# A change to a kernel

A Trainium2 kernel in raw Bass. Each change is traced through the code before it is run; then its result is given, and at the end why.

## The inputs

The reference program's inputs, by name, type and shape:

~~~text
x: float32 [128, 32, 256]
ctx_1024: float32 [128, 257, 256]
L0_xattn_Wq: float32 [256, 256]
L0_xattn_bq: float32 [256]
L0_xattn_Wk: float32 [256, 256]
L0_xattn_bk: float32 [256]
L0_xattn_Wv: float32 [256, 256]
L0_xattn_bv: float32 [256]
L0_xattn_Wo: float32 [256, 256]
L0_xattn_bo: float32 [256]
L0_attn_w_Q: float32 [256, 256]
L0_attn_w_K: float32 [256, 256]
L0_attn_w_V: float32 [256, 256]
L0_ffn_router_w: float32 [8, 256]
L0_ffn_w_gate: float32 [8, 512, 256]
L0_ffn_w_up: float32 [8, 512, 256]
L0_ffn_w_down: float32 [8, 256, 512]
L1_xattn_Wq: float32 [256, 256]
L1_xattn_Wo: float32 [256, 256]
L1_attn_W_qkv: float32 [256, 3072]
L1_attn_W_out: float32 [1024, 256]
L1_ffn_weight: float32 [256, 256]
~~~

## The kernel

This version passes the check below. Parts that the changes do not touch are left out, as marked.

~~~python
from contextlib import ExitStack
import numpy as np
import concourse.bass as bass
from concourse import mybir
F32 = mybir.dt.float32
F32R = mybir.dt.float32r
BF16 = mybir.dt.bfloat16
U32 = mybir.dt.uint32
ALU = mybir.AluOpType
ACT = mybir.ActivationFunctionType
AX_X = mybir.AxisListType.X
P = 128
B, T, D = 128, 32, 256
S = 257
S_EVEN = S + 1
KD = D // P
H = 16
# ... lines 18 to 20 left out
SB = -(-S // 32)
SP = SB * 32
# ... lines 23 to 25 left out
XD = D // H
HG = 4
E, HID = 8, 512
# ... lines 29 to 37 left out
CROSS = ("x0", "x1")
SELF = ("s0", "s1")
class Count:
    def __init__(self, nc, stack, name, events, by=1):
        self.sem, self.name, self.by = stack.enter_context(nc.semaphore(name)), name, by
# ... lines 43 to 45 left out
    def at(self, *event):
        assert self.events[self.raised] == event, (self.name, self.events[self.raised], event)
        self.raised += 1
        return self.sem, self.by
class Engine:
    def __init__(self, do):
        self.do, self.seen = do, {}
    def wait_ge(self, count, *event):
        value = count.value[event]
        if self.seen.get(count.name, 0) < value:
            self.do.wait_ge(count.sem, value)
            self.seen[count.name] = value
# ... lines 58 to 63 left out
        before, self.emptied[slot] = self.emptied[slot], (count, *event)
# ... lines 65 to 68 left out
class Signals:
    def __init__(self, nc, stack):
        def count(name, events, by=1):
            return Count(nc, stack, name, events, by)
        def cross(*ranges, tags=CROSS):
            return grid(tags, *ranges)
# ... lines 75 to 78 left out
        for tag, names in (("x0", "qkvo"), ("s0", "qkv"), ("moe", ("router",)), ("x1", "qo"),
                           ("s1", ("qkv0", "qkv1", "qkv2", "out"))):
            for n in names:
                self.w_in[tag, n] = count(f"w_in_{tag}_{n}", [(i,) for i in range(pieces_of(tag, n))], 16)
        pieces = [(tag, n, i) for tag, n in self.w_in if n != "o" for i in range(pieces_of(tag, n))]
        self.w_hi, self.w_lo = count("w_hi", pieces), count("w_lo", pieces)
        self.ln_stats = count("ln_stats", grid(STAGES, s, range(GPS)))
        self.ln_aggr = count("ln_aggr", grid(STAGES, s, range(GPS)))
        self.ln_var = count("ln_var", grid(STAGES, s))
        self.ln_rstd = count("ln_rstd", grid(STAGES, s))
        self.ln_xn = count("ln_xn", grid(STAGES, s))
        self.ln_T = count("ln_T", grid(STAGES, s, k))
        self.xT_hi, self.xT_lo = (count("xT_" + n, grid(STAGES, s, k)) for n in ("hi", "lo"))
        self.pad, self.bq = count("pad", cross()), count("bq", [()])
        self.ctx_in = [count(f"ctx_in{i}", cross(g[i::2]), 16) for i in range(2)]
# ... lines 94 to 107 stand in the diff
        self.s_qT_ps, self.s_kT_ps = (count(f"s_{n}T_ps", grid(s, k)) for n in "qk")
        self.s_v_ps, self.s_x0 = count("s_v_ps", grid(g)), count("s_x0", grid(g))
        half = range(F1 // 512)
        self.s_v = count("s_v", [("s0", n, 0) for n in g] + grid(("s1",), g, half))
        self.s_score, self.s_max, self.s_shift, self.s_exp, self.s_probT, self.s_sum, self.s_inv, self.s_pv, self.s_out = (
            count("s_" + n, grid(SELF, g)) for n in ("score", "max", "shift", "exp", "probT", "sum", "inv", "pv", "out"))
        self.logit_ps, self.logitT, self.logit_T, self.logit = (
            count(n, grid(s)) for n in ("logit_ps", "logitT", "logit_T", "logit"))
        self.route = count("route", grid(range(13)))
        self.route_exp, self.route_top, self.route_which, self.share = (
            count(n, [()]) for n in ("route_exp", "route_top", "route_which", "share"))
        self.e_in = [count(f"e_in_{n}", grid(range(E)), 16) for n in ("gate", "up", "down")]
        self.e_hi, self.e_lo = ([count(f"e_{h}_{n}", grid(range(E))) for n in ("gate", "up", "down")] for h in ("hi", "lo"))
        n, h = range(E * SG), range(KH)
        self.gate_ps, self.up_ps, self.silu, self.hid32, self.hid_hi, self.hid_lo = (
            count(name, grid(n, h)) for name in ("gate_ps", "up_ps", "silu", "hid32", "hid_hi", "hid_lo"))
# ... lines 124 to 137 left out
def grid(*ranges):
    out = [()]
    for r in ranges:
        out = [(*head, x) for head in out for x in r]
    return out
# ... lines 143 to 147 left out
    steps = []
# ... lines 149 to 160 left out
class Weight(Split):
# ... lines 162 to 166 left out
        self.columns = int(np.prod(shape[1:])) // len(stages)
    def load(self, sp):
        for i, stage in enumerate(self.stages):
            sp.do.dma_start(stage[:, 0:self.columns], self.dram[:, i * self.columns:(i + 1) * self.columns]).then_inc(
                *self.s.w_in[self.tag, self.name].at(i))
    def split_hi(self, act):
        for i, stage in enumerate(self.stages):
            c = slice(i * self.columns, (i + 1) * self.columns)
            act.wait_ge(self.s.w_in[self.tag, self.name], len(self.stages) - 1)
            act.do.activation(self.hi[:, c], stage[:, 0:self.columns], ACT.Copy).then_inc(*self.s.w_hi.at(self.tag, self.name, i))
    def split_lo(self, dve):
        for i, stage in enumerate(self.stages):
# ... lines 179 to 181 left out
            dve.do.tensor_tensor(self.lo[:, c], stage[:, 0:self.columns], self.hi[:, c].bitcast(F32), ALU.subtract).then_inc(
# ... lines 183 to 189 left out
class LayerNorm:
# ... lines 191 to 226 left out
    def at(self, t, i, k):
        return t[:, k, :] if t.shape[2] == GPS * P else t[:, k, i * GPS * P:(i + 1) * GPS * P]
    def keep_hi(self, act, i, k, ring, dest=None):
        act.wait_ge(self.s.ln_T, self.tag, i, k)
        act.do.activation(self.at((dest or self.dest).hi, i, k), ring["xT", i, k][:, :], ACT.Copy).then_inc(
# ... lines 232 to 241 left out
class CrossAttention:
    def __init__(self, nc, stack, s, tag, X, ctx, consts, mats, biases, first):
        self.s, self.tag, self.X, self.ctx, self.consts, self.biases, self.first = s, tag, X, ctx, consts, biases, first
        def sb(name, shape, dt=F32):
            return stack.enter_context(nc.sbuf_tensor(f"{name}_{tag}", shape, dt))
        def split(name, shape):
            return Split(nc, stack, f"{name}_{tag}", shape)
        self.xT = split("xT", [P, KD, GPS * P])
        self.ln = LayerNorm(nc, stack, s, tag, X, consts, self.xT)
        self.q = [sb(f"q{i}", [P, KD, BPS, 2, T]) for i in range(2)]
# ... lines 252 to 262 stand in the diff
        self.attn = [sb(f"attn{i}", [P, HG, BPG, T]) for i in range(2)]
        self.v_is_k = "v" not in mats
        self.matrices = [n for n in "qkv" if n in mats]
        self.w = {n: Weight(nc, stack, s, tag, n, mats[n], [sb(f"w_in_{n}", [P, KD * D])]) for n in self.matrices}
# ... lines 267 to 276 stand in the diff
            self.w[n].load(sp)
        sp.do.dma_start(self.w_out[:, :, :], self.w_out_dram).then_inc(*s.w_in[tag, "o"].at(0))
        def load_ctx(g):
            if g >= 2:
# ... lines 281 to 317 stand in the diff
        s, tag, w, banks = self.s, self.tag, self.w, self.banks
        def project_q(n, m):
            bank, emptied = banks.take(("q", n, m), s.q, tag, n, m, 1)
            self.ln.await_turned(pe, n)
# ... lines 322 to 337 left out
        def project_v(b, j):
# ... lines 339 to 345 left out
            split_product(pe, bank[:, 0:SP], lambda k: w["v"].part(k, j * P, (j + 1) * P),
                          lambda k: self.ctxT[b % 3].pair(lambda t: t[:, k, :]), KD).then_inc(*s.v_ps.at(b, j))
        def scores(b):
            pe.wait_ge(s.k, tag, b, KD - 1)
            pe.wait_ge(s.q, tag, b // BPS, KD - 1, 1)
            if b:
                pe.wait_ge(s.exp, tag, b - 1, HG - 1)
            for r in range(HG):
                rows = slice(r * T, (r + 1) * T)
                for m in range(KD):
                    q = self.q[b // BPS % 2][rows, m, slot(b), :, :].rearrange("p x q -> p (x q)")
                    ins = pe.do.matmul(self.ps[m * 2 * T:(m + 1) * 2 * T, r, 0:S], q, self.kT[b % 3][rows, m, 0:S],
# ... lines 358 to 371 stand in the diff
            pe.wait_ge(s.weighed, tag, p)
            if emptied:
                pe.wait_ge(*emptied)
            pe.do.transpose(bank[:, 0:P], self.weighed[p % 2][:, :], self.consts["ident"][:, :]).then_inc(*s.weighed_T.at(tag, p))
        def project_out(a):
            out = [banks.take(("o", 2 * a + c), s.x_out, tag, 2 * a + c) for c in range(2)]
            pe.wait_ge(s.attn, tag, 4 * a + 3)
# ... lines 379 to 382 left out
            for r in range(HG):
                for c, (bank, _) in enumerate(out):
                    rows = slice(c * 2 * T, (c + 1) * 2 * T)
                    ins = pe.do.matmul(bank[:, 0:D], self.attn[a % 2][rows, r, :, :].rearrange("p k q -> p (k q)"),
# ... lines 387 to 418 left out
    def scalar(self, act):
        s, tag, banks = self.s, self.tag, self.banks
        def q(n, m):
# ... lines 422 to 426 left out
            for x in range(2):
                act.do.activation(self.q[n % 2][:, m, :, x, :], banks["q", n, m][:, :].rearrange("p (s q) -> p s q", q=T),
                                  ACT.Identity, bias=self.bq[:, m, x:x + 1] if self.biases else 0.0,
                                  scale=self.consts["pair_scale"][:, x:x + 1]).then_inc(*s.q.at(tag, n, m, x))
        def ctx_hi(b):
# ... lines 432 to 435 left out
            act.do.activation(self.ctxT[b % 3].hi[:, :, 0:S], self.ctx_in[g % 2][:, :, j, :], ACT.Copy).then_inc(
                *s.ctx_hi.at(tag, b))
        def k(b):
            n = SP if self.v_is_k else S
# ... lines 440 to 446 stand in the diff
                if self.biases:
                    act.do.activation(out, src, ACT.Identity, bias=self.biases["k"][:, m:m + 1]).then_inc(*s.k.at(tag, b, m))
# ... lines 449 to 468 stand in the diff
        for piece in range(KD):
            self.ln.keep_hi(act, 0, piece, banks)
        for b in range(3):
            ctx_hi(b)
        for m in range(KD):
            q(0, m)
        k(0)
# ... lines 476 to 483 stand in the diff
                exponentials(i)
            if i + 2 < B:
                k(i + 2)
# ... lines 487 to 491 left out
    def vector(self, dve):
        s, tag, banks = self.s, self.tag, self.banks
        def find_max(b, half):
            dve.wait_ge(s.score, tag, b)
            if b >= 2:
                dve.wait_ge(s.exp, tag, b - 2, HG - 1)
            r = slice(2 * half, 2 * half + 2)
            dve.do.tensor_reduce(self.neg_max[b % 2][:, r], self.ps[:, r, 0:S], AX_X, ALU.max, negate=True).then_inc(
# ... lines 500 to 526 stand in the diff
            if a >= 2:
                dve.wait_ge(s.o_ps, tag, a - 2)
            out, src = self.attn[a % 2][:, :, k, :], banks["weighed", p][:, 0:P].rearrange("p (r q) -> p r q", q=T)
            if self.biases:
                dve.do.tensor_tensor(out, src, self.biases["v"][:, :].unsqueeze(2).to_broadcast([P, HG, T]), ALU.add).then_inc(
                    *s.attn.at(tag, p))
            else:
                dve.do.tensor_copy(out, src).then_inc(*s.attn.at(tag, p))
        def add_out(g):
            dve.wait_ge(s.o_ps, tag, g // 2)
            dve.do.tensor_tensor(self.X[:, g, :], self.X[:, g, :], banks["o", g][:, 0:D], ALU.add).then_inc(*s.x_out.at(tag, g))
        dve.wait_ge(s.const_in, "o")
# ... lines 539 to 544 stand in the diff
        if self.biases:
            for m in range(KD):
                ins = dve.do.tensor_scalar(self.bq[:, m, :], self.consts["pair_scale"][:, :], self.biases["q"][:, m:m + 1], None,
                                           ALU.mult)
# ... lines 549 to 551 left out
            self.ln.take_stats(dve, 0, j)
        self.ln.scale(dve, 0)
        for n in self.matrices:
            self.w[n].split_lo(dve)
        for piece in range(KD):
            self.ln.keep_lo(dve, 0, piece, banks)
        dve.wait_ge(s.pad, tag)
        lead = 0 if self.v_is_k else 2
        for b in range(lead):
# ... lines 561 to 566 stand in the diff
            if i % 8 == 4 and i >= 12:
                add_out((i - 12) // 4)
                add_out((i - 12) // 4 + 1)
            if i % 2 == 1 and 5 <= i < B + 5:
                keep_attn((i - 5) // 2)
            if i + lead < B:
# ... lines 573 to 580 stand in the diff
            if n < SG and j in (1, 2):
                dve.wait_ge(s.x_in[n])
                for half in range(GPS // 2):
                    self.ln.take_stats(dve, n, (j - 1) * (GPS // 2) + half)
            if n < SG and j == 3:
                self.ln.scale(dve, n)
    def gpsimd(self, pool):
        s, tag = self.s, self.tag
        def ctx_lo(b):
            g, j = b // BPG, b % BPG
            pool.wait_ge(s.ctx_in[g % 2], tag, g)
            if b >= 3:
                pool.wait_ge(s.k_ps, tag, b - 3, KD - 1)
# ... lines 594 to 606 stand in the diff
        for b in range(3):
            ctx_lo(b)
        for i in range(B + 6):
            n, j = i // BPS + 1, i % BPS
            if i + 3 < B:
# ... lines 612 to 619 stand in the diff
                    pool.do.tensor_tensor(self.X[:, g, :], self.X[:, g, :], self.biases["o"][:, :], ALU.add).then_inc(
                        *s.x_bias.at(tag, g))
class HeadOrder:
    def __init__(self, R, head, cells):
        self.R, self.NH = R, H // R
        self.cells = cells
        self.column = {head(r, n): (r * self.NH + n) * T for r in range(R) for n in range(self.NH)}
class SelfSoftmax:
# ... lines 628 to 650 left out
    def softmax(self, dve, g):
        s, tag, t, e = self.s, self.tag, self.t, g % 2
        R, NH = self.order.R, self.order.NH
        src = self.score
# ... lines 655 to 659 left out
        if self.bound is not None:
# ... lines 661 to 665 left out
            src = self.cell(t["shifted"][e][:, :])
        dve.do.tensor_reduce(self.stat(t["neg_max"][e][:, :]), src, AX_X, ALU.max, negate=True).then_inc(*s.s_max.at(tag, g))
        dve.wait_ge(s.s_max, tag, g)
        dve.do.tensor_tensor(self.cell(t["shifted"][e][:, :]), src,
                             self.stat(t["neg_max"][e][:, :]).unsqueeze(3).to_broadcast([P, R, NH, T]), ALU.add).then_inc(
# ... lines 671 to 674 left out
        dve.do.transpose(t["probT"][e][:, :], t["prob"][e][:, :]).then_inc(*s.s_probT.at(tag, g))
        dve.do.tensor_reduce(t["sums"][e][:, :], t["prob"][e][:, :].rearrange("p (h q) -> p h q", q=T), AX_X, ALU.add).then_inc(
            *s.s_sum.at(tag, g))
        dve.wait_ge(s.s_sum, tag, g)
        own, sums = self.order.cells(t["inv"][e][:, :]), self.stat(t["sums"][e][:, :])
        if len(own.shape) == 4:
            sums = sums.rearrange("p r (m e) -> p r m e", m=own.shape[2])
        dve.do.reciprocal(own, sums).then_inc(*s.s_inv.at(tag, g))
    def weigh(self, pe, g, out, v, dv):
        s, tag, probT = self.s, self.tag, self.t["probT"][g % 2]
        pe.wait_ge(s.s_probT, tag, g)
        for h in range(H):
            c0 = self.order.column[h]
            for b in range(BPG):
                rows = slice(b * T, (b + 1) * T)
# ... lines 690 to 693 left out
    t |= {n: [sb(f"{n}{i}", [P, H]) for i in range(2)] for n in ("neg_max", "sums", "inv")}
    return t
class SelfAttention0:
    def __init__(self, nc, stack, s, X, consts, mats):
        self.s, self.X, self.consts = s, X, consts
        tag = self.tag = "s0"
        def sb(name, shape, dt=F32):
            return stack.enter_context(nc.sbuf_tensor(f"{name}_{tag}", shape, dt))
# ... lines 702 to 706 left out
        self.kT = [sb(f"kT{i}", [P, KD, PAIR, GPS * P]) for i in range(2)]
# ... lines 708 to 713 left out
        self.banks = Ring([stack.enter_context(nc.psum_tensor(f"ps_{i}_{tag}", [P, 512], F32)) for i in range(2)])
# ... lines 715 to 723 left out
    def tensor(self, pe):
        s, tag, banks, w = self.s, self.tag, self.banks, self.w
        def project(i, name, m):
            kept, done = (s.s_qT, s.s_qT_ps) if name == "q" else (s.s_kT, s.s_kT_ps)
# ... lines 728 to 733 left out
            split_product(pe, bank[:, :], lambda k: w[name].part(k, m * P, (m + 1) * P),
                          lambda k: self.xT[i % 2].pair(lambda a: a[:, k, :]), KD).then_inc(*done.at(i, m))
# ... lines 736 to 743 left out
        def q_k(g):
            q, k, c0 = self.qT[g // GPS % 2], self.kT[g // GPS % 2], g % GPS * P
            rows = lambda r: slice(r * T, (r + 1) * T)
# ... lines 747 to 773 left out
    def scalar(self, act):
        s, tag, banks = self.s, self.tag, self.banks
        def keep_qk(i, name, m):
            kept, done = (s.s_qT, s.s_qT_ps) if name == "q" else (s.s_kT, s.s_kT_ps)
            act.wait_ge(done, i, m)
            if i >= 2:
                act.wait_ge(s.s_score, tag, (i - 1) * GPS - 1)
            if name == "q":
                act.do.activation(self.qT[i % 2][:, m, :], banks[name, i, m][:, :], ACT.Copy).then_inc(*kept.at(i, m))
# ... lines 783 to 800 left out
        for g in range(G + 1):
            i, j = g // GPS, g % GPS
            if g < G:
# ... lines 804 to 806 left out
                act.do.activation(self.v[g % 2][:, :], banks["v", g][:, 0:D], ACT.Copy).then_inc(*s.s_v.at(tag, g, 0))
# ... lines 808 to 814 left out
    def vector(self, dve):
        s, tag, banks = self.s, self.tag, self.banks
# ... lines 817 to 832 left out
        for g in range(G + 1):
# ... lines 834 to 838 left out
            if g:
# ... lines 840 to 843 left out
                dve.do.tensor_tensor(self.add[(g - 1) % 2][:, :].rearrange("p (h d) -> p h d", d=XD), self.out(g - 1),
                                     self.t["inv"][(g - 1) % 2][:, :].unsqueeze(2).to_broadcast([P, H, XD]), ALU.mult).then_inc(
# ... lines 846 to 862 left out
class ExpertTiles:
# ... lines 864 to 867 left out
        self.share, self.logit, self.prob, self.hot = (keep(n, [P, G, E]) for n in ("share", "logit", "prob", "hot"))
# ... lines 869 to 879 left out
    def split_hi(self, act, e, i):
# ... lines 881 to 883 left out
        act.do.activation(self.w[e % 2][i].hi[:, :], self.stage[:, i, :], ACT.Copy).then_inc(*self.s.e_hi[i].at(e))
# ... lines 885 to 891 left out
class Router:
    def __init__(self, nc, stack, s, X, consts, mats, tiles):
        self.s, self.consts, self.tiles = s, consts, tiles
        def sb(name, shape, dt=F32):
            return stack.enter_context(nc.sbuf_tensor(f"{name}_moe", shape, dt))
# ... lines 897 to 899 left out
        self.banks = Ring([stack.enter_context(nc.psum_tensor(f"ps_{i}_moe", [P, 512], F32)) for i in range(4)])
# ... lines 901 to 905 left out
        s, banks = self.s, self.banks
# ... lines 907 to 929 left out
    def scalar(self, act):
        s, banks = self.s, self.banks
        self.router.split_hi(act)
        for i in range(SG + 1):
# ... lines 934 to 936 left out
            if i:
# ... lines 938 to 941 left out
                act.do.activation(self.logitT[n % 2][:, :], banks["logitT", n][0:E, :], ACT.Copy).then_inc(*s.logitT.at(n))
                act.wait_ge(s.logit_T, n)
                act.do.activation(self.tiles.logit[:, n * GPS:(n + 1) * GPS, :],
                                  banks["logit", n][:, 0:GPS * E].rearrange("p (g e) -> p g e", e=E), ACT.Copy).then_inc(
# ... lines 946 to 967 left out
class Experts:
    def __init__(self, nc, stack, s, X, consts, tiles):
        self.s, self.X, self.consts, self.tiles = s, X, consts, tiles
        def sb(name, shape, dt=F32):
            return stack.enter_context(nc.sbuf_tensor(f"{name}_moe", shape, dt))
# ... lines 973 to 975 left out
        self.gate_banks, self.up_banks, self.y_banks = (
            [stack.enter_context(nc.psum_tensor(f"ps_{n}{i}_moe", [P, 512], F32)) for i in range(c)]
# ... lines 978 to 1012 left out
    def scalar(self, act):
        s = self.s
        for n in range(E * SG + 1):
            for h in range(KH):
                if n < E * SG:
# ... lines 1018 to 1025 left out
                    act.do.activation(self.hid[n % 2].hi[:, h, :], self.hid32[u % 2][:, :], ACT.Copy).then_inc(*s.hid_hi.at(n, h))
                if n == 0 and h == 0:
                    act.wait_ge(s.route, 1)
                    act.do.activation(self.tiles.prob[:, :, :], self.tiles.logit[:, :, :], ACT.Exp).then_inc(*s.route_exp.at())
# ... lines 1030 to 1032 left out
    def vector(self, dve):
        s, t = self.s, self.tiles
        spread = lambda a: a.unsqueeze(2).to_broadcast([P, G, E])
        def route_softmax():
# ... lines 1037 to 1041 left out
            dve.do.tensor_reduce(t.stat[:, :], t.prob[:, :, :], AX_X, ALU.add).then_inc(*s.route.at(2))
            dve.wait_ge(s.route, 2)
            dve.do.reciprocal(t.stat[:, :], t.stat[:, :]).then_inc(*s.route.at(3))
            dve.wait_ge(s.route, 3)
            dve.do.tensor_tensor(t.prob[:, :, :], t.prob[:, :, :], spread(t.stat[:, :]), ALU.mult).then_inc(*s.route.at(4))
# ... lines 1047 to 1057 left out
        def route_shares():
# ... lines 1059 to 1061 left out
            dve.do.reciprocal(t.stat[:, :], t.stat[:, :]).then_inc(*s.route.at(7))
            dve.wait_ge(s.route, 7)
            dve.do.tensor_tensor(t.top[:, :, 0:2], t.top[:, :, 0:2], t.stat[:, :].unsqueeze(2).to_broadcast([P, G, 2]),
                                 ALU.mult).then_inc(*s.route.at(8))
            dve.wait_ge(s.route, 8)
            number = self.consts["numbers"][:, :].unsqueeze(1).to_broadcast([P, G, E])
            for n, dst in enumerate((t.share[:, :, :], t.hot[:, :, :])):
                dve.do.tensor_tensor(dst, number, spread(t.which_f[:, :, n]), ALU.is_equal).then_inc(*s.route.at(9 + 2 * n))
                dve.wait_ge(s.route, 9 + 2 * n)
                dve.do.tensor_tensor(dst, dst, spread(t.top[:, :, n]), ALU.mult).then_inc(*s.route.at(10 + 2 * n))
            dve.wait_ge(s.route, 12)
            dve.do.tensor_tensor(t.share[:, :, :], t.share[:, :, :], t.hot[:, :, :], ALU.add).then_inc(*s.share.at())
        def hidden(n, h):
# ... lines 1075 to 1080 left out
            dve.do.tensor_tensor(self.hid32[u % 2][:, :], self.up_banks[u % 2][:, :], self.silu[u % 2][:, :], ALU.mult).then_inc(
# ... lines 1082 to 1088 left out
        def add_y(n, j):
# ... lines 1090 to 1094 left out
            dve.do.scalar_tensor_tensor(out=self.X[:, g, :], in0=self.y_banks[j][:, 0:D], scalar=t.share[:, g, e:e + 1],
                                        in1=self.X[:, g, :], op0=ALU.mult, op1=ALU.add).then_inc(*s.y.at(n, j))
# ... lines 1097 to 1108 left out
class BitLinear:
    def __init__(self, nc, stack, s, X, consts, weight, banks, out):
        self.s, self.X, self.consts, self.weight, self.banks, self.out = s, X, consts, weight, banks, out
        def sb(name, shape, dt=F32):
            return stack.enter_context(nc.sbuf_tensor(f"{name}_bit", shape, dt))
        self.w32 = sb("w32", [P, KD * D])
        self.row = sb("row", [P, 1])
# ... lines 1116 to 1118 left out
        self.var, self.rstd, self.top, self.inv, self.back = (sb(n, [P, G]) for n in ("var", "rstd", "top", "inv", "back"))
# ... lines 1120 to 1126 left out
    def sum_weight(self, pe):
        bank, _ = self.banks.take("bit_w", self.s.bit_w, 1)
        pe.wait_ge(self.s.bit_w, 0)
        pe.do.matmul(bank[:, 0:1], self.consts["ones"][:, :], self.row[:, :], start=True, stop=True).then_inc(*self.s.bit_sum.at())
    def quantise_weight(self, dve):
        s, w32 = self.s, self.w32
        dve.wait_ge(s.bit_w_in)
        dve.do.tensor_reduce(self.row[:, :], w32[:, :], AX_X, ALU.add, apply_absolute_value=True).then_inc(*s.bit_w.at(0))
        dve.wait_ge(s.bit_sum)
        dve.do.tensor_scalar(self.wscale[:, :], self.banks["bit_w"][:, 0:1], 1.0 / (D * D), 1e-8, ALU.mult, ALU.add).then_inc(
            *s.bit_w.at(1))
        dve.wait_ge(s.bit_w, 1)
        dve.do.reciprocal(self.inv_scale[:, :], self.wscale[:, :]).then_inc(*s.bit_w.at(2))
        dve.wait_ge(s.bit_w, 2)
        dve.do.tensor_scalar(w32[:, :], w32[:, :], self.inv_scale[:, 0:1], ROUND, ALU.mult, ALU.add).then_inc(*s.bit_w.at(3))
# ... lines 1142 to 1160 left out
    def quantise(self, dve, i):
# ... lines 1162 to 1174 left out
        dve.do.reciprocal(self.inv[:, sg], self.top[:, sg]).then_inc(*s.bit_inv.at(i))
        dve.do.tensor_scalar(self.back[:, sg], self.top[:, sg], self.wscale[:, 0:1], 1.0 / 127.0, ALU.mult, ALU.mult).then_inc(
# ... lines 1177 to 1197 left out
    def keep_turned(self, act, g):
# ... lines 1199 to 1201 left out
        act.do.activation(self.zT[g % 3][:, :], self.banks["z", g][:, 0:D], ACT.Copy).then_inc(*self.s.bit_zT.at(g))
# ... lines 1203 to 1212 left out
    def add(self, dve, g):
        dve.wait_ge(self.s.bit_y_ps, g)
        dve.wait_ge(self.s.bit_back, g // GPS)
        dve.do.scalar_tensor_tensor(out=self.X[:, g, :], in0=self.banks["bit_y", g][:, 0:D], scalar=self.back[:, g:g + 1],
                                    in1=self.X[:, g, :], op0=ALU.mult, op1=ALU.add).then_inc(*self.s.bit_x.at(g))
class SelfAttention1:
    def __init__(self, nc, stack, s, X, consts, mats, out):
        self.s, self.X, self.consts = s, X, consts
        tag = self.tag = "s1"
        def sb(name, shape, dt=F32):
            return stack.enter_context(nc.sbuf_tensor(f"{name}_{tag}", shape, dt))
# ... lines 1224 to 1229 left out
        self.qT, self.kT = ([sb(f"{n}{i}", [P, F1 // P, P]) for i in range(2)] for n in ("qT", "kT"))
        self.v = [sb(f"v{i}", [P, F1]) for i in range(2)]
        self.t = softmax_tiles(sb)
        self.attn = sb("attn", [P, F1])
# ... lines 1234 to 1238 left out
        self.banks = Ring([stack.enter_context(nc.psum_tensor(f"ps_{i}_{tag}", [P, 512], F32)) for i in range(4)])
# ... lines 1240 to 1252 left out
    def steps(self):
        for g in range(G + 2 + 2 * GPS):
            done, j = divmod(g - GPS - 2, GPS)
# ... lines 1256 to 1263 left out
    def tensor(self, pe):
        s, tag, banks, ident = self.s, self.tag, self.banks, self.consts["ident"]
# ... lines 1266 to 1277 left out
        def turn(g, i, c):
            bank, emptied = banks.take(("rot", g, i, c), s.r_qkT, g, i, c)
            src = self.rot[self.turns(g, i, c)][:, :, :].rearrange("p h d -> p (h d)")
# ... lines 1281 to 1309 left out
        for g, now, before, out, n, j, done, jd, last in self.steps():
# ... lines 1311 to 1346 left out
    def scalar(self, act):
        s, tag, banks = self.s, self.tag, self.banks
# ... lines 1349 to 1353 left out
        def keep_v(g, c):
# ... lines 1355 to 1357 left out
            act.do.activation(self.v[g % 2][:, c * 512:(c + 1) * 512], banks["qkv", g, 2, c][:, :], ACT.Copy).then_inc(
                *s.s_v.at(tag, g, c))
        def keep_turned(g, i, c):
# ... lines 1361 to 1363 left out
            act.do.activation((self.qT, self.kT)[i][g % 2][:, 4 * c:4 * c + 4, :],
                              banks["rot", g, i, c][:, :].rearrange("p (n q) -> p n q", q=P), ACT.Copy).then_inc(*s.r_qkT.at(g, i, c))
        def attn_hi(g, c):
# ... lines 1367 to 1369 left out
            act.do.activation(self.attnT.hi[:, c * 512:(c + 1) * 512], banks["attn", g, c][:, :], ACT.Copy).then_inc(*s.a_hi.at(g, c))
# ... lines 1371 to 1374 left out
        for g, now, before, out, n, j, done, jd, last in self.steps():
# ... lines 1376 to 1393 left out
    def vector(self, dve):
        s, tag, banks = self.s, self.tag, self.banks
# ... lines 1396 to 1400 left out
        def rotate(g, i, c):
# ... lines 1402 to 1407 left out
            dve.do.tensor_tensor(self.turned[e][:, :, :], b3, cos, ALU.mult).then_inc(*s.r_turned.at(g, i, c))
# ... lines 1409 to 1418 left out
            dve.do.tensor_tensor(self.attnT.lo[:, at], banks["attn", g, c][:, :], self.attnT.hi[:, at].bitcast(F32),
                                 ALU.subtract).then_inc(*s.a_lo.at(g, c))
# ... lines 1421 to 1428 left out
        for g, now, before, out, n, j, done, jd, last in self.steps():
# ... lines 1430 to 1459 left out
            if before:
# ... lines 1461 to 1464 left out
                dve.do.tensor_tensor(self.attn[:, :].rearrange("p (h d) -> p h d", d=D1), self.out,
                                     self.t["inv"][(g - 1) % 2][:, :].unsqueeze(2).to_broadcast([P, H, D1]), ALU.mult).then_inc(
# ... lines 1467 to 1480 left out
        for g, now, before, out, n, j, done, jd, last in self.steps():
# ... lines 1482 to 1489 left out
def build(nc, a, out):
    with ExitStack() as stack:
        def sb(name, shape):
            return stack.enter_context(nc.sbuf_tensor(name, shape, F32))
# ... lines 1494 to 1499 left out
        pe, dve, act, pool, sp = Engine(nc.tensor), Engine(nc.vector), Engine(nc.scalar), Engine(nc.gpsimd), Engine(nc.sync)
        def load_x(sp, i):
            sp.do.dma_start(X[:, i * GPS:(i + 1) * GPS, :], a["x"][:, i * GPS:(i + 1) * GPS, :]).then_inc(*s.x_in[i].at())
        def load_constants(sp):
            load_x(sp, 0)
            sp.do.dma_start(table[:, :], a["tables"]).then_inc(*s.const_in.at("tables"))
            for n, t in biases.items():
                src = a["b_" + n]
                sp.do.dma_start(t[:, :], src.partition_broadcast(P) if n == "o" else src).then_inc(*s.const_in.at(n))
        def run(stage, first=None):
            with nc.Block() as block:
                @block.tensor
                def _(eng):
# ... lines 1513 to 1517 left out
                def _(eng):
# ... lines 1519 to 1522 left out
                if not isinstance(stage, Experts):
                    @block.gpsimd
                    def _(eng):
# ... lines 1526 to 1528 left out
                def _(eng):
# ... lines 1530 to 1532 left out
                def _(eng):
# ... lines 1534 to 1547 left out
        with ExitStack() as own:
            run(CrossAttention(nc, own, s, "x1", X, a["ctx"], consts, {n: a["x1_" + n] for n in "qo"}, None, None))
        with ExitStack() as own:
            run(SelfAttention1(nc, own, s, X, consts, {"qkv": a["s1_qkv"], "out": a["s1_out"], "bit": a["bit_weight"]}, out))
def tables():
    rows = np.arange(P)
    position = rows % T
    freqs = 1.0 / 10000.0 ** (np.arange(0, D1, 2) / D1)
    angle = (np.arange(T)[:, None].astype(np.float32) * freqs[None, :].astype(np.float32))[position]
    sin = np.repeat(np.sin(angle), 2, axis=1)
    sin[:, 0::2] *= -1.0
# ... lines 1559 to 1565 stand in the diff
        "numbers": np.tile(np.arange(E), (P, 1)),
        "ones": np.ones((P, P)),
        "of_pair": rows[:, None] // XD % 2 == np.arange(2)[None, :],
        "minus_half": np.full((P, GPS), -0.5),
    }
    assert {n: t.shape[1] for n, t in out.items()} == TABLES
    return {"tables": np.concatenate([out[n] for n in TABLES], axis=1).astype(np.float32)}
BATCHES = np.arange(B).reshape(B // 8, 4, 2).transpose(0, 2, 1).reshape(-1)
def lay_out(i):
    def pieces(m):
        return m.reshape(m.shape[0] // P, P, m.shape[1]).transpose(1, 0, 2)
# ... lines 1577 to 1583 stand in the diff
    o = columns(8 * (group // 2) + 2 * r + group % 2, row % XD)
    a = {
        "x": i["x"][BATCHES].reshape(G, P, D).transpose(1, 0, 2),
        "ctx": i["ctx_1024"].transpose(0, 2, 1).reshape(G, BPG, KD, P, S).transpose(0, 3, 2, 1, 4),
        "x0_q": pieces(i["L0_xattn_Wq"].T[:, qk]), "x0_k": pieces(i["L0_xattn_Wk"].T[:, qk]),
        "x0_v": pieces(i["L0_xattn_Wv"].T[:, v]), "x0_o": i["L0_xattn_Wo"].T[o].reshape(P, HG, D),
        "b_q": i["L0_xattn_bq"][qk].reshape(KD, P).T, "b_k": i["L0_xattn_bk"][qk].reshape(KD, P).T,
        "b_v": i["L0_xattn_bv"][o].reshape(P, HG), "b_o": i["L0_xattn_bo"],
# ... lines 1592 to 1594 left out
        "moe_gate": np.stack([pieces(m.T) for m in i["L0_ffn_w_gate"]]),
        "moe_up": np.stack([pieces(m.T) for m in i["L0_ffn_w_up"]]),
        "moe_down": np.stack([pieces(m.T) for m in i["L0_ffn_w_down"]]),
        "x1_q": pieces(i["L1_xattn_Wq"].T[:, qk]), "x1_o": i["L1_xattn_Wo"].T[o].reshape(P, HG, D),
# ... lines 1599 to 1603 left out
def kernel(**inputs):
# ... lines 1605 to 1608 left out
    aps = {n: nc.dram_tensor(n, t.shape, F32, kind="ExternalInput").ap() for n, t in arrays.items()}
# ... lines 1610 to 1612 left out
    rows = r.results[0]["out"].transpose(1, 0, 2).reshape(B, T, D)
    return rows[np.argsort(BATCHES)]
~~~

## The check

Each version is built for the chip and then run in the instruction-level simulator with its race detector on. The run must end, and the outputs must be finite and agree with the reference within bounds. A version can fail by a data race, a semaphore race, a deadlock, NaN or inf, wrong values, a read of memory that it has not written, or a refusal by the build. The simulator fills memory that was never written with NaN and refuses most reads of bytes that still belong to an earlier tile. The race detector takes semaphore waits and drains, with what follows from them, as order. Queue order serves between TensorE's matmuls and transposes, except in the row-tile case below; on another engine it does not order a compute instruction's write after an earlier compute instruction's read, whatever the distance. It also counts as data races, when nothing orders them, two engines on one PSUM bank and 32-partition quadrant, reads included; two matmuls from different row tiles of one tiling mode into one bank and quadrant; and two Pool instructions in which different Q7 cores both read or both write the same 16 partitions, the cores being counted from each operand's start partition. A wait on an engine's compute instruction covers its earlier compute instructions. Most reads of SBUF or PSUM bytes last written under another tensor's name are refused, padding included.

## Change 1, to the kernel above

~~~diff
--- before.py
+++ after.py
@@ -94,14 +94,13 @@
         self.ctx_hi, self.ctx_lo = count("ctx_hi", cross(b)), count("ctx_lo", cross(b))
         self.q_ps, self.q = count("q_ps", cross(s, k)), count("q", cross(s, k, range(2)))
         self.k_ps, self.k = count("k_ps", cross(b, k)), count("k", cross(b, k))
-        self.k_placed = [count(f"k_placed{i}", grid(b[i::3], h, range(2)), 16) for i in range(3)]
         self.v_ps = count("v_ps", grid(b, range(2)))
-        self.v = count("v", grid(("x0",), b, range(2)) + grid(("x1",), b, (1,)))
+        self.v = count("v", cross(b, k))
         self.score, self.neg_max, self.exp = count("score", cross(b)), count("neg_max", cross(b, range(2))), count("exp", cross(b, h))
-        self.inv, self.prob, self.prob_T = (count(n, cross(b)) for n in ("inv", "prob", "prob_T"))
-        self.v_zero, self.v_placed = count("v_zero", cross()), [count(f"v_placed{i}", cross(b[i::4], h), 16) for i in range(4)]
-        self.pv = count("pv", cross(b))
-        self.weighed, self.weighed_T, self.attn = (count(n, cross(p)) for n in ("weighed", "weighed_T", "attn"))
+        self.prob_T, self.pv = count("prob_T", cross(b)), count("pv", cross(b))
+        self.v_zero = count("v_zero", cross())
+        self.v_placed = [count(f"v_placed{i}", grid(("x0",), b[i::4], (0,)) + grid(("x1",), b[i::4], h), 16) for i in range(4)]
+        self.inv, self.weighed, self.weighed_T, self.attn = (count(n, cross(p)) for n in ("inv", "weighed", "weighed_T", "attn"))
         self.o_ps, self.x_out = count("o_ps", cross(range(G // 2))), count("x_out", cross(g))
         self.x_bias = count("x_bias", cross(g, tags=("x0",)))
         self.s_qT, self.s_kT = (count(f"s_{n}T", grid(s, k)) for n in "qk")
@@ -252,11 +251,10 @@
         self.ctx_in = [sb(f"ctx_in{i}", [P, KD, BPG, S]) for i in range(2)]
         self.ctxT = [split(f"ctxT{i}", [P, KD, SP]) for i in range(3)]
         self.kT = [sb(f"kT{i}", [P, KD, SP]) for i in range(3)]
-        self.v = [sb(f"v{i}", [P, SB, HG * XD]) for i in range(3)]
-        self.v_wide = [sb(f"v_wide{i}", [P, HG, SB, HG * XD]) for i in range(4)]
+        self.v = [sb(f"v{i}", [P, HG, SB, XD + 1]) for i in range(3)]
+        self.v_wide = [sb(f"v_wide{i}", [P, HG, HG, SB, XD + 1]) for i in range(4)]
         self.neg_max = [sb(f"neg_max{i}", [P, HG]) for i in range(2)]
-        self.sums = [sb(f"sums{i}", [P, HG]) for i in range(2)]
-        self.inv = [sb(f"inv{i}", [P, HG]) for i in range(2)]
+        self.inv = [sb(f"inv{i}", [P, 2, HG]) for i in range(2)]
         self.prob = [sb(f"prob{i}", [P, HG, SP]) for i in range(3)]
         self.probT = [sb(f"probT{i}", [P, HG, SP]) for i in range(3)]
         self.weighed = [sb(f"weighed{i}", [P, P]) for i in range(2)]
@@ -267,10 +265,9 @@
         self.w.setdefault("k", self.w["q"])
         self.w_out, self.w_out_dram = sb("w_o", [P, HG, D]), mats["o"]
         self.bq = sb("bq", [P, KD, 2]) if biases else None
-        self.kP = [sb(f"kP{i}", [P, KD, SP]) for i in range(3)] if self.v_is_k else None
         self.ps = stack.enter_context(nc.psum_tensor(f"ps_score_{tag}", [P, HG, 512], F32))
         self.banks = Ring([stack.enter_context(nc.psum_tensor(f"ps_{i}_{tag}", [P, 512], F32)) for i in range(3)])
-        self.ps_v = stack.enter_context(nc.psum_tensor(f"ps_v_{tag}", [P, 2, HG, XD], F32))
+        self.ps_v = stack.enter_context(nc.psum_tensor(f"ps_v_{tag}", [P, 2, HG, XD + 1], F32))
     def sync(self, sp):
         s, tag = self.s, self.tag
         for n in self.matrices:
@@ -281,37 +278,30 @@
                 sp.wait_ge(s.ctx_hi, tag, (g - 1) * BPG - 1)
                 sp.wait_ge(s.ctx_lo, tag, (g - 1) * BPG - 1)
             sp.do.dma_start(self.ctx_in[g % 2][:, :, :, :], self.ctx[g]).then_inc(*s.ctx_in[g % 2].at(tag, g))
+        square = HG * SB * (XD + 1)
+        pitch = HG * square
         def place_v(b):
-            sp.wait_ge(s.v, tag, b, 1)
+            src, dst, done = self.v[b % 3], self.v_wide[b % 4][:, 0, :, :, :].tensor, s.v_placed[b % 4]
+            sp.wait_ge(s.v, tag, b, KD - 1)
             if b >= 4:
                 sp.wait_ge(s.pv, tag, b - 4)
             else:
                 sp.wait_ge(s.v_zero, tag)
-            for i in range(HG):
-                rows = slice(i * T, (i + 1) * T)
-                sp.do.dma_start(self.v_wide[b % 4][rows, i, :, :], self.v[b % 3][rows, :, :]).then_inc(*s.v_placed[b % 4].at(tag, b, i))
-        def place_k(b):
-            sp.wait_ge(s.k, tag, b, KD - 1)
-            if b >= 3:
-                sp.wait_ge(s.v, tag, b - 3, 1)
-            for m in range(KD):
-                for x in range(2):
-                    i = 2 * m + x
-                    for j in range(2):
-                        sp.do.dma_start(self.kP[b % 3][i * T:(i + 1) * T, j, :],
-                                        self.kT[b % 3][64 * j + x:64 * (j + 1):2, m, :]).then_inc(*s.k_placed[b % 3].at(b, i, j))
+            if self.v_is_k:
+                n = SB * (XD + 1)
+                for r in range(HG):
+                    own = bass.AP(dst, r * n, [[pitch, T], [T * pitch + square, HG], [1, n]])
+                    sp.do.dma_start(own, src[r * T:(r + 1) * T, :, :, :].rearrange("p i n d -> p i (n d)")).then_inc(*done.at(tag, b, r))
+            else:
+                own = bass.AP(dst, 0, [[T * pitch + square, HG], [pitch, T], [1, square]])
+                sp.do.dma_start(own, src[:, :, :, :].rearrange("p r n d -> p (r n d)")).then_inc(*done.at(tag, b, 0))
         load_ctx(0)
         load_ctx(1)
         if self.first:
             for i in range(1, SG):
                 self.first(sp, i)
-        if self.v_is_k:
-            place_k(0)
-            place_k(1)
         for i in range(B):
             place_v(i)
-            if self.v_is_k and i + 2 < B:
-                place_k(i + 2)
             if i % BPG == 1 and (i + 7) // BPG < G:
                 load_ctx((i + 7) // BPG)
     def tensor(self, pe):
@@ -358,14 +348,14 @@
                                        start=True, stop=True)
             ins.then_inc(*s.score.at(tag, b))
         def weigh_v(b):
-            pe.wait_ge(s.v_placed[b % 4], tag, b, HG - 1)
+            pe.wait_ge(s.v_placed[b % 4], tag, b, HG - 1 if self.v_is_k else 0)
             pe.wait_ge(s.prob_T, tag, b)
             if b >= 2:
                 pe.wait_ge(s.weighed, tag, b // 2 - 1)
             for n in range(SB):
                 for r in range(HG):
                     ins = pe.do.matmul(self.ps_v[r * T:(r + 1) * T, b % 2, :, :], self.probT[b % 3][:, r, n * T:(n + 1) * T],
-                                       self.v_wide[b % 4][:, :, n, r * XD:(r + 1) * XD], start=n == 0, stop=n == SB - 1)
+                                       self.v_wide[b % 4][:, :, r, n, :], start=n == 0, stop=n == SB - 1)
             ins.then_inc(*s.pv.at(tag, b))
         def turn_weighed(p):
             bank, emptied = banks.take(("weighed", p), s.attn, tag, p)
@@ -440,7 +430,7 @@
             if b >= 3:
                 act.wait_ge(s.score, tag, b - 3)
                 if self.v_is_k:
-                    act.wait_ge(s.k_placed[b % 3], b - 3, HG - 1, 1)
+                    act.wait_ge(s.v, tag, b - 3, KD - 1)
             for m in range(KD):
                 act.wait_ge(s.k_ps, tag, b, m)
                 out, src = self.kT[b % 3][:, m, 0:n], banks["k", b, m][:, 0:n]
@@ -449,20 +439,12 @@
                 else:
                     act.do.activation(out, src, ACT.Copy).then_inc(*s.k.at(tag, b, m))
         def exponentials(b):
-            if b >= 2:
-                act.wait_ge(s.inv, tag, b - 2)
             if b >= 3:
                 act.wait_ge(s.prob_T, tag, b - 3)
             for r in range(HG):
                 act.wait_ge(s.neg_max, tag, b, r // 2)
-                act.do.activation(self.prob[b % 3][:, r, 0:S], self.ps[:, r, 0:S], ACT.Exp, bias=self.neg_max[b % 2][:, r:r + 1],
-                                  accum_out=self.sums[b % 2][:, r:r + 1]).then_inc(*s.exp.at(tag, b, r))
-        def keep_weighed(p):
-            act.wait_ge(s.pv, tag, 2 * p + 1)
-            if p >= 2:
-                act.wait_ge(s.weighed_T, tag, p - 2)
-            act.do.activation(self.weighed[p % 2][:, :], self.ps_v[:, :, :, :].rearrange("p c i d -> p (c i d)"), ACT.Copy).then_inc(
-                *s.weighed.at(tag, p))
+                act.do.activation(self.prob[b % 3][:, r, 0:S], self.ps[:, r, 0:S], ACT.Exp, bias=self.neg_max[b % 2][:, r:r + 1]).then_inc(
+                    *s.exp.at(tag, b, r))
         act.wait_ge(s.const_in, "o")
         for n in self.matrices:
             self.w[n].split_hi(act)
@@ -476,8 +458,6 @@
         k(1)
         for i in range(B + 6):
             n, j = i // BPS + 1, i % BPS
-            if i % 2 == 0 and 4 <= i < B + 4:
-                keep_weighed((i - 4) // 2)
             if i + 3 < B:
                 ctx_hi(i + 3)
             if i < B:
@@ -500,27 +480,32 @@
                 *s.neg_max.at(tag, b, half))
         def turn_v(b):
             if b >= 3:
-                dve.wait_ge(s.v_placed[(b - 3) % 4], tag, b - 3, HG - 1)
-            out = self.v[b % 3][:, :, :].rearrange("p n (j d) -> p j n d", j=2)
-            if self.v_is_k:
-                dve.wait_ge(s.k_placed[b % 3], b, HG - 1, 1)
-                dve.do.transpose(out, self.kP[b % 3][:, :, :].rearrange("p j (n t) -> p j n t", t=T)).then_inc(*s.v.at(tag, b, 1))
-            else:
-                for j in range(2):
-                    dve.wait_ge(s.v_ps, b, j)
-                    dve.do.transpose(out[:, j], banks["v", b, j][:, 0:SP].rearrange("p (n t) -> p n t", t=T)).then_inc(
-                        *s.v.at(tag, b, j))
+                dve.wait_ge(s.v_placed[(b - 3) % 4], tag, b - 3, HG - 1 if self.v_is_k else 0)
+            for m in range(KD):
+                if self.v_is_k:
+                    dve.wait_ge(s.k, tag, b, m)
+                    src, out = self.kT[b % 3][:, m, :], self.v[b % 3][:, 2 * m:2 * m + 2, :, 0:XD]
+                else:
+                    dve.wait_ge(s.v_ps, b, m)
+                    src, out = banks["v", b, m][:, 0:SP], self.v[b % 3][:, 2 * m:2 * m + 2, :, 0:XD]
+                dve.do.transpose(out.rearrange("p x n d -> p n x d"), src.rearrange("p (n x d) -> p n x d", x=2, d=XD)).then_inc(
+                    *s.v.at(tag, b, m))
         def turn_prob(b):
-            dve.wait_ge(s.prob, tag, b)
+            dve.wait_ge(s.exp, tag, b, HG - 1)
             if b >= 3:
                 dve.wait_ge(s.pv, tag, b - 3)
             flat = lambda t: t[:, :, :].rearrange("p r t -> p (r t)")
             dve.do.transpose(flat(self.probT[b % 3]), flat(self.prob[b % 3])).then_inc(*s.prob_T.at(tag, b))
-        def normalise(b):
-            dve.wait_ge(s.exp, tag, b, HG - 1)
-            if b >= 2:
-                dve.wait_ge(s.prob, tag, b - 2)
-            dve.do.reciprocal(self.inv[b % 2][:, :], self.sums[b % 2][:, :]).then_inc(*s.inv.at(tag, b))
+        def keep_weighed(p):
+            dve.wait_ge(s.pv, tag, 2 * p + 1)
+            dve.do.reciprocal(self.inv[p % 2][:, :, :], self.ps_v[:, :, :, XD]).then_inc(*s.inv.at(tag, p))
+            if p >= 2:
+                dve.wait_ge(s.weighed_T, tag, p - 2)
+            dve.wait_ge(s.inv, tag, p)
+            cells = lambda a: a.rearrange("p c i d -> p (c i) d")
+            dve.do.tensor_tensor(self.weighed[p % 2][:, :].rearrange("p (i d) -> p i d", d=XD), cells(self.ps_v[:, :, :, 0:XD]),
+                                 self.inv[p % 2][:, :, :].rearrange("p c i -> p (c i)").unsqueeze(2).to_broadcast([P, 2 * HG, XD]),
+                                 ALU.mult).then_inc(*s.weighed.at(tag, p))
         def keep_attn(p):
             a, k = p // 4, p % 4
             dve.wait_ge(s.weighed_T, tag, p)
@@ -539,6 +524,8 @@
         for t in self.ctxT:
             dve.do.memset(t.hi[:, :, S:SP].bitcast(F32), 0.0)
             dve.do.memset(t.lo[:, :, S:SP].bitcast(F32), 0.0)
+        for t in self.v:
+            dve.do.memset(t[:, :, :, XD:XD + 1], 1.0)
         for t in self.prob:
             ins = dve.do.memset(t[:, :, S:SP], 0.0)
         ins.then_inc(*s.pad.at(tag))
@@ -561,6 +548,8 @@
             turn_v(b)
         for i in range(B + 6):
             n, j = i // BPS + 1, i % BPS
+            if i % 2 == 0 and 4 <= i < B + 4:
+                keep_weighed((i - 4) // 2)
             if i < B:
                 find_max(i, 0)
                 find_max(i, 1)
@@ -573,8 +562,6 @@
                 turn_v(i + lead)
             if 1 <= i <= B:
                 turn_prob(i - 1)
-            if i < B:
-                normalise(i)
             if n < SG and j in (4, 5):
                 dve.wait_ge(s.q_ps, tag, n - 1, KD - 1)
                 self.ln.keep_lo(dve, n, j - 4, banks)
@@ -594,13 +581,8 @@
             pool.wait_ge(s.ctx_hi, tag, b)
             pool.do.tensor_tensor(self.ctxT[b % 3].lo[:, :, 0:S], self.ctx_in[g % 2][:, :, j, :],
                                   self.ctxT[b % 3].hi[:, :, 0:S].bitcast(F32), ALU.subtract).then_inc(*s.ctx_lo.at(tag, b))
-        def normalise(b):
-            pool.wait_ge(s.inv, tag, b)
-            t = self.prob[b % 3][:, :, 0:S]
-            pool.do.tensor_tensor(t, t, self.inv[b % 2][:, :].unsqueeze(2).to_broadcast([P, HG, S]), ALU.mult).then_inc(
-                *s.prob.at(tag, b))
         for t in self.v_wide:
-            ins = pool.do.memset(t[:, :, :, :], 0.0)
+            ins = pool.do.memset(t[:, :, :, :, :], 0.0)
         ins.then_inc(*s.v_zero.at(tag))
         pool.wait_ge(s.const_in, "o")
         self.ln.root(pool, 0)
@@ -612,8 +594,6 @@
                 ctx_lo(i + 3)
             if n < SG and j == 2:
                 self.ln.root(pool, n)
-            if i < B:
-                normalise(i)
             if self.biases and i % 8 == 4 and i >= 12:
                 for g in ((i - 12) // 4, (i - 12) // 4 + 1):
                     pool.wait_ge(s.x_out, tag, g)
@@ -1559,7 +1539,7 @@
     big = np.finfo(np.float32).max
     out = {
         "ident": np.eye(P),
-        "pair_scale": (rows[:, None] % 2 == np.arange(2)[None, :]) * XD ** -0.5,
+        "pair_scale": (rows[:, None] // XD % 2 == np.arange(2)[None, :]) * XD ** -0.5,
         "causal": np.where(position[:, None] >= np.arange(T)[None, :], big, NEG_INF),
         "cos": np.repeat(np.cos(angle), 2, axis=1),
         "sin": sin,
@@ -1577,7 +1557,7 @@
     def columns(head, d):
         return (head * XD + d).reshape(-1)
     piece, row = np.arange(KD)[:, None], np.arange(P)[None, :]
-    qk = columns(8 * piece + 2 * (row // T) + row % 2, row % T // 2)
+    qk = columns(8 * piece + 2 * (row // T) + row // XD % 2, row % XD)
     v = columns(8 * (row // 64) + 2 * (2 * piece + row % T // XD) + row // T % 2, row % XD)
     r, row = np.arange(HG)[None, :], np.arange(P)[:, None]
     group = row % 64 // XD
~~~

### Trace

**Step 1. The diff, hunk by hunk.**
- Counts: `k_placed`, `prob` go; `v` becomes `cross(b, k)`; `inv` is per pair p; `v_placed` has one event per b for x0 and four for x1.
- Tiles: `v` is [P,4,9,17], `v_wide` [P,4,4,9,17], `inv` [P,2,4]; `sums` and `kP` go; `ps_v` is [P,2,4,17].
- `sync`: `place_k` goes; `place_v` uses hand-built destinations.
- `tensor`: new wait index and `v_wide` slice in `weigh_v`.
- `scalar`: `k` waits on `v`; `exponentials` loses `accum_out` and the `inv` wait; `keep_weighed` leaves.
- `vector`: `turn_v`, `turn_prob`, `keep_weighed`; memset of column 16; `normalise` goes.
- `gpsimd`: `normalise` goes; the memset gains a dimension.
- Host: `pair_scale` and `qk` go by `row // XD % 2`.

**Step 2. Space.** S=257 gives SB=9, SP=288. `v` goes from 2304 to 2448 B, three times: +432. `v_wide` goes from 9216 to 9792 B, four times: +2304. x0 therefore grows by about 2.7 KB; x1 drops `kP` (6912 B) and shrinks. The LayerNorm tiles are left out, so the total cannot be formed. `ps_v` takes 2*4*17*4 = 544 B, inside one 2 KiB bank, and 4+3+1 = 8 banks stands.

**Step 3. Does the host layout match the transposes?** In x1, channel row 32r+16x+d of piece m is head 8m+2r+x. The transpose puts it at `v[32r+t, 2m+x, n, d]`. With i=2m+x, scores lie in rows i*32+q of bank r, because `ps[m*2*T:(m+1)*2*T, r]` holds (x,q). So head (i,r) must stand at partition i*32+t, block i, column r. The x1 source `src[r*T:(r+1)*T]`, "p i (n d)", sent to i*(T*pitch+square)+t*pitch+r*153, names just that place. In x0, row 32i+16x+d of piece m is head 8(i//2)+2(2m+x)+i%2, r=2m+x, with i already the partition group. The intended address is again block i, column r. `pair_scale` masks rows by `rows // XD % 2`, as the new `qk` does, and `b_q`, `b_k`, `x1_q` use the same `qk`.

**Step 4. The sum column.** `memset(t[:, :, :, XD:XD + 1], 1.0)` writes it under `v`'s name before the first `turn_v`, and the transposes write 0:XD only. SP waits for `v` (b,1), a later DVE instruction, which covers the memset. Pads 257..287 of `prob` are 0, so column 16 sums exactly 257 exponentials. Pad keys are finite: `ctxT` is zeroed there and `k` copies SP columns in x1. Off-diagonal blocks of `v_wide` are zero from Pool, through SP's wait on `v_zero` for b<4.

**Step 5. Operands.** `out.rearrange("p x n d -> p n x d")` has [9,2,16] with steps 17,153,1; source is [9,2,16] contiguous. Each group of 32 elements is one (x,d) block. The Trainium skill asks for dims that divide by 32: 288 per partition does; it does not say whether the innermost run must itself be 32. The matmul has 4*17 = 68 fp32 columns in one bank, with 32 output rows in quadrant r. `start` at n=0 clears only bits of the finished other half. The DVE multiply reads one PSUM tensor; (c i) merges, since 4*17=68.

**Step 6. Is `ps_v` safe with its new reader?** `keep_weighed(p)` waits for pv(2p+1). PE's next write, b=2p+2, waits for weighed(p); that covers the earlier reciprocal too. At p=0, 1 and 15 this holds. Does the reciprocal overwrite `inv[p%2]` while pair p-2 is read? Weigh_v(2p+1) had waited for weighed(p-1), so pv(2p+1) carries the end of the older multiply. `weighed[p%2]` waits for weighed_T(p-2). The new inv value is read behind `wait_ge(s.inv, tag, p)`.

**Step 7. Removed waits.** `exponentials(b)` writes `prob[b%3]` behind prob_T(b-3), its only remaining reader. The `inv` wait guarded `sums`, which is gone. `find_max(b)` rewrites `neg_max` behind exp(b-2). `turn_prob` waits for exp(b,3) and pv(b-3). In x1, `k(b)` overwrites `kT` behind score(b-3) and v(b-3,1), covering PE and DVE readers. `turn_v` waits for the placement of b-3, at index 3 or 0 as v_placed is built.

**Step 8. Counts on `v_placed`.** For x0 each semaphore rises 16 per b. For x1 it rises 64 over four DMAs, and PE waits for the full total. The next batch on that slot starts behind pv(b-4), itself after that wait; no increment of another batch can fill it.

**Step 9. Can DVE block too early?** At i=4 it waits for pv(1), which needs prob_T(1), made at i=2, and v_placed(1). At i=34 it waits for pv(31), needing prob_T(31) from i=32. At i=12 it waits for pv(9) before `add_out(0)`. A cycle would need PE to take an output bank again before weigh_v(9). PE's loop is left out, so this rests unproved; printed lines show no cycle.

**Step 10. What do the hand-built destinations address?** x1 uses `[[pitch, T], [T*pitch + square, HG], [1, n]]`, pitch 2448 and square 612. Dim 1 steps 32 partitions plus one block. x0 puts 32 partitions plus a block in dim 0 and one partition in dim 1. Read flat, both stay in the tensor: the last x0 element is 3*(78336+612)+31*2448+611 = 313343, below 128*2448 = 313344. In the Trainium skill's DMA page, a later SBUF dimension that steps partitions builds and runs but mis-addresses on silicon: the partition comes from dim 0 alone. By that reading x1's i=1 lands 78948 elements along one partition, leaving diagonal blocks unset. Zero sums would then give a reciprocal of zero. The check, however, is the build and the simulator, and no printed line shows whether they read such a pattern flat.

**Step 11. Shapes.** x0's destination is [4,32,612] and its source [128,612]: 78336 elements each, in the same order. Whether equal counts suffice for the builder is not printed. x1's shapes agree, [32,4,153].

**Step 12. Weighing.** Layout, sum column, slot reuse and PSUM order all close. The riskiest access is the diagonal `own`. Read flat it is exact, by the addresses of step 3, and in bounds, by the last-element count of step 10; read as the silicon does, x0 fails at its first placed batch, as inf, wrong values or an access out of bounds. Secondary risks are the unequal DMA shapes and the unseen PE loop. The forecast leans narrowly to a pass under flat addressing.

Verdict before the run: it passes the check (chance of passing: 56 in 100).

### Result

The version was refused by the build.

~~~text
ValueError: This dma_start's SBUF side shifts by 612 element(s) at each of the 4 steps of dimension 0. Over 64 or 128 partitions from partition 0 or 64 that is not supported. Issue one dma_start for each step of dimension 0. Refused (out, then in_) for APs v_wide0_x0 and v0_x0 with shapes [4, 32, 612] and [128, 1, 612]; aps [[78948, 4], [2448, 32], [1, 612]] and [[612, 128], [1, 1], [1, 612]]
  line 1497, in run: @block.sync
  line 1502, in _: stage.sync(sp)
  line 304, in sync: place_v(i)
  line 297, in place_v: sp.do.dma_start(own, src[:, :, :, :].rearrange("p r n d -> p (r n d)")).then_inc(*done.at(tag, b, 0))
~~~

## Why change 1 failed

Another version passed the same check. Against the failing version (the hunks that bear on the fault; one other is left out):

~~~diff
--- before.py
+++ after.py
@@ -99,7 +99,8 @@
         self.score, self.neg_max, self.exp = count("score", cross(b)), count("neg_max", cross(b, range(2))), count("exp", cross(b, h))
         self.prob_T, self.pv = count("prob_T", cross(b)), count("pv", cross(b))
         self.v_zero = count("v_zero", cross())
-        self.v_placed = [count(f"v_placed{i}", grid(("x0",), b[i::4], (0,)) + grid(("x1",), b[i::4], h), 16) for i in range(4)]
+        self.v_placed = [count(f"v_placed{i}", cross(b[i::4], h), 16) for i in range(4)]
+        self.v_left = [count(f"v_left{i}", grid(b[i::4]), 16) for i in range(4)]
         self.inv, self.weighed, self.weighed_T, self.attn = (count(n, cross(p)) for n in ("inv", "weighed", "weighed_T", "attn"))
         self.o_ps, self.x_out = count("o_ps", cross(range(G // 2))), count("x_out", cross(g))
         self.x_bias = count("x_bias", cross(g, tags=("x0",)))
@@ -265,6 +266,8 @@
         self.w.setdefault("k", self.w["q"])
         self.w_out, self.w_out_dram = sb("w_o", [P, HG, D]), mats["o"]
         self.bq = sb("bq", [P, KD, 2]) if biases else None
+        self.v_out = [nc.dram_tensor(f"v_out{i}_{tag}", (P, HG * SB * (XD + 1)), F32, kind="Internal").ap()
+                      for i in range(4)] if self.v_is_k else None
         self.ps = stack.enter_context(nc.psum_tensor(f"ps_score_{tag}", [P, HG, 512], F32))
         self.banks = Ring([stack.enter_context(nc.psum_tensor(f"ps_{i}_{tag}", [P, 512], F32)) for i in range(3)])
         self.ps_v = stack.enter_context(nc.psum_tensor(f"ps_v_{tag}", [P, 2, HG, XD + 1], F32))
@@ -278,30 +281,42 @@
                 sp.wait_ge(s.ctx_hi, tag, (g - 1) * BPG - 1)
                 sp.wait_ge(s.ctx_lo, tag, (g - 1) * BPG - 1)
             sp.do.dma_start(self.ctx_in[g % 2][:, :, :, :], self.ctx[g]).then_inc(*s.ctx_in[g % 2].at(tag, g))
-        square = HG * SB * (XD + 1)
-        pitch = HG * square
+        def leave_v(b):
+            sp.wait_ge(s.v, tag, b, KD - 1)
+            if b >= 4:
+                sp.wait_ge(s.v_placed[b % 4], tag, b - 4, HG - 1)
+            sp.do.dma_start(self.v_out[b % 4], self.v[b % 3][:, :, :, :].rearrange("p i n d -> p (i n d)")).then_inc(
+                *s.v_left[b % 4].at(b))
         def place_v(b):
-            src, dst, done = self.v[b % 3], self.v_wide[b % 4][:, 0, :, :, :].tensor, s.v_placed[b % 4]
-            sp.wait_ge(s.v, tag, b, KD - 1)
+            if self.v_is_k:
+                sp.wait_ge(s.v_left[b % 4], b)
+            else:
+                sp.wait_ge(s.v, tag, b, KD - 1)
             if b >= 4:
                 sp.wait_ge(s.pv, tag, b - 4)
             else:
                 sp.wait_ge(s.v_zero, tag)
-            if self.v_is_k:
-                n = SB * (XD + 1)
-                for r in range(HG):
-                    own = bass.AP(dst, r * n, [[pitch, T], [T * pitch + square, HG], [1, n]])
-                    sp.do.dma_start(own, src[r * T:(r + 1) * T, :, :, :].rearrange("p i n d -> p i (n d)")).then_inc(*done.at(tag, b, r))
-            else:
-                own = bass.AP(dst, 0, [[T * pitch + square, HG], [pitch, T], [1, square]])
-                sp.do.dma_start(own, src[:, :, :, :].rearrange("p r n d -> p (r n d)")).then_inc(*done.at(tag, b, 0))
+            for i in range(HG):
+                rows = slice(i * T, (i + 1) * T)
+                out = self.v_wide[b % 4][rows, i, :, :, :].rearrange("p r n d -> p r (n d)")
+                if self.v_is_k:
+                    src = self.v_out[b % 4].rearrange("(r t) (i e) -> i t r e", r=HG, i=HG)[i]
+                else:
+                    src = self.v[b % 3][rows, :, :, :].rearrange("p r n d -> p r (n d)")
+                sp.do.dma_start(out, src).then_inc(*s.v_placed[b % 4].at(tag, b, i))
         load_ctx(0)
         load_ctx(1)
         if self.first:
             for i in range(1, SG):
                 self.first(sp, i)
-        for i in range(B):
-            place_v(i)
+        for i in range(B + 1):
+            if self.v_is_k:
+                if i < B:
+                    leave_v(i)
+                if i:
+                    place_v(i - 1)
+            elif i < B:
+                place_v(i)
             if i % BPG == 1 and (i + 7) // BPG < G:
                 load_ctx((i + 7) // BPG)
     def tensor(self, pe):
@@ -348,7 +363,7 @@
                                        start=True, stop=True)
             ins.then_inc(*s.score.at(tag, b))
         def weigh_v(b):
-            pe.wait_ge(s.v_placed[b % 4], tag, b, HG - 1 if self.v_is_k else 0)
+            pe.wait_ge(s.v_placed[b % 4], tag, b, HG - 1)
             pe.wait_ge(s.prob_T, tag, b)
             if b >= 2:
                 pe.wait_ge(s.weighed, tag, b // 2 - 1)
@@ -480,7 +495,10 @@
                 *s.neg_max.at(tag, b, half))
         def turn_v(b):
             if b >= 3:
-                dve.wait_ge(s.v_placed[(b - 3) % 4], tag, b - 3, HG - 1 if self.v_is_k else 0)
+                if self.v_is_k:
+                    dve.wait_ge(s.v_left[(b - 3) % 4], b - 3)
+                else:
+                    dve.wait_ge(s.v_placed[(b - 3) % 4], tag, b - 3, HG - 1)
             for m in range(KD):
                 if self.v_is_k:
                     dve.wait_ge(s.k, tag, b, m)
~~~

The rule comes from the message: over 64 or 128 partitions from partition 0 or 64, the SBUF side of a `dma_start` may not shift inside the row at each step of dimension 0.

x0's branch builds `bass.AP(dst, 0, [[T * pitch + square, HG], [pitch, T], [1, square]])`. With `square` = 4\*9\*17 = 612 and `pitch` = 4\*612 = 2448, the outer step is 32\*2448 + 612 = 78948: 32 whole partitions plus 612 elements. Four such steps of 32 partitions cover 128 from partition 0. The build stops while tracing x0's `place_v`.

The repair issues four DMAs, each from `self.v[b % 3][rows, :, :, :]` to `self.v_wide[b % 4][rows, i, :, :, :]`. The diagonal shift becomes a fixed index per DMA, as the kernel before the change did it. `v_placed` gets four events per batch in both stages, and the waits on it in `weigh_v` and in x0's `turn_v` use `HG - 1`. This cures the fault.

x1's pattern, `[[pitch, T], [T * pitch + square, HG], [1, n]]`, was never reached, so its result is not run. The DMA page says such a later partition step builds and mis-addresses; for x0's form the message instead shows a refusal. The passing version has neither form: x1 stages `v` through `v_out` in DRAM and writes plain row slices.

On a chip. The build refuses this version, so no program exists and nothing reaches a chip.

The trace in hindsight. Step 10 found the right line and the right numbers, then went wrong in what it drew from a true remark, "no printed line shows whether they read such a pattern flat". It treated the builder as a choice between flat reading and silent mis-addressing, and left refusal out. Step 12 repeated that and made the forecast rest on "a pass under flat addressing", with an in-bounds count (313343 below 313344) offered as the closing fact. Being in bounds says nothing of legality.

The printed code showed the oddity: dimension 0 steps 78948, which is no multiple of the row 2448, so each step changes partition and column together. The SBUF page has the partition step be exactly one row for compute engines, and the DMA page takes the partition from dim 0 alone. The first does not govern a DMA; the second left dimension 1, which steps one partition, without a supported reading. Step 11 worried about the [4, 32, 612] and [128, 612] shapes; the message raises no objection to them.

Step 10's suspicion of x1's later-dimension partition step was not tested by this run; that form is absent from the passing version.

To carry over. When a change merges per-block DMAs into one hand-built SBUF pattern, divide the step of every dimension by the row length: over 64 or 128 partitions from partition 0 or 64, an outer step that is whole partitions plus a remainder, here 78948 = 32\*2448 + 612 over 128 partitions, is refused. An in-bounds flat count does not make it legal.
